# A change to a kernel

A Trainium2 kernel in Tile. Each change is traced through the code before it is run; then its result is given, and at the end why.

## The inputs

The reference program's inputs, by name, type and shape:

~~~text
x: float32 [8, 100, 1024]
ctx_2048: float32 [8, 722, 1024]
L0_attn_Wq: float32 [1024, 1024]
L0_attn_Wk: float32 [1024, 1024]
L0_attn_Wv: float32 [1024, 2048]
L0_attn_Wg: float32 [1024, 2048]
L0_attn_Wo: float32 [2048, 1024]
L0_attn_g_norm_weight: float32 [256]
L0_xattn_wq: float32 [1024, 2048]
L0_xattn_wk: float32 [1024, 512]
L0_xattn_wv: float32 [1024, 512]
L0_xattn_wo: float32 [2048, 1024]
L0_xattn_wk_ctx: float32 [1024, 512]
L0_xattn_wv_ctx: float32 [1024, 512]
L0_xattn_q_norm_w: float32 [128]
L0_xattn_k_norm_w: float32 [128]
L0_ffn_w_gate: float32 [4096, 1024]
L0_ffn_w_up: float32 [4096, 1024]
L0_ffn_w_down: float32 [1024, 4096]
~~~

## The kernel

This version passes the check below.

~~~python
import math
import concourse.bass as bass
import concourse.tile as tile
from concourse import bass_isa, mybir
from concourse.masks import make_identity
from concourse._compat import with_exitstack
F32 = mybir.dt.float32
FR = mybir.dt.float32r
AF = mybir.ActivationFunctionType
ALU = mybir.AluOpType
PSUM = bass.MemoryType.PSUM
DRAM = bass.MemoryType.DRAM
RED = bass_isa.ReduceOp
P = 128
B, T, D = 8, 100, 1024
NB = 4
N = NB * T
KT = D // P
QT = KT // 2
SC, SH = 722, 362
SN = [SH, SC - SH]
NC = 7
ORDER = (6, 5, 0, 1, 2, 3, 4)
C5 = SC - 5 * P
R6 = SC + T - 6 * P
T6 = T - R6
N6 = 4 * R6
NH1 = 8
NKV = 4
NHID = 32
GRP = 4
UNITS = NHID // 2
NE = 6
LAST = 3
CUT = 4 * T
NEG = -1.0e30
LN_EXP = "natural_log_exp_and_others"
@with_exitstack
def decoder_layer(ctx, tc, xT, cT, w1, wo1, w2, wo2, wc, w3, wd, gw, qw, kw, trig, dec, mask, out):
    nc = tc.nc
    def sbuf(name, bufs, side=None):
        return tc.tile_pool(name=name, bufs=bufs, side=side, reuse_waits="tile")
    cp = ctx.enter_context(sbuf("const", 1))
    wp = ctx.enter_context(sbuf("wp", 1))
    dr = ctx.enter_context(tc.tile_pool(name="dr", bufs=1, space=DRAM))
    ps = ctx.enter_context(tc.tile_pool(name="ps", bufs=1, space=PSUM))
    banks = {"a": 3, "s": 4, "v": 1}
    def bank(tag):
        return ps.tile([P, 512], F32, tag=tag, name=tag, bufs=banks[tag])
    def f32(ap):
        return ap.bitcast(F32)
    def bt(ap):
        return ap.rearrange("p (b t) -> p b t", b=NB)
    def split(dst, src):
        split2(dst[:, 0], dst[:, 1], src)
    def split2(hi, lo, src):
        nc.scalar.copy(hi, src)
        nc.vector.tensor_tensor(lo, src, f32(hi), ALU.subtract)
    def load_w(src):
        st = wp.tile([P, KT * P], F32, tag="wst", name="wst", bufs=3)
        nc.sync.dma_start(out=st, in_=src)
        w = wp.tile([P, 2, KT * P], FR, tag="w", name="w", bufs=4)
        split(w, st)
        return w
    def load_ws(i):
        w = wp.tile([P, 2, KT * P], FR, tag="w", name="w", bufs=4)
        nc.sync.dma_start(out=f32(w), in_=f32(wcd[i]))
        return w
    def mm3(acc, lh, ll, rh, rl, start, stop):
        nc.tensor.matmul(acc, lh, rh, start=start, stop=False)
        nc.tensor.matmul(acc, lh, rl, start=False, stop=False)
        nc.tensor.matmul(acc, ll, rh, start=False, stop=stop)
    def mmw(acc, w, k, rh, rl, start, stop):
        c = slice(k * P, (k + 1) * P)
        mm3(acc, w[:, 0, c], w[:, 1, c], rh, rl, start, stop)
    turn = [0]
    def acc_tag():
        turn[0] += 1
        return "aaasss"[turn[0] % 6]
    def proj(w, z, n=N, tag="a"):
        acc = bank(tag)[:, :n]
        for k in range(KT):
            t = z[k // QT]
            mmw(acc, w, k, t[:, 0, k % QT, :n], t[:, 1, k % QT, :n], k == 0, k == KT - 1)
        return acc
    def ln_exp():
        tc.keep_in_program_order(nc.scalar.preload_act_table_set(LN_EXP))
    def inv_root(pool, ss, eps, n=N):
        r = pool.tile([P, n], F32, tag="r0", name="r0")
        nc.scalar.activation(r, ss, AF.Ln, bias=eps)
        nc.scalar.activation(r, r, AF.Exp, scale=-0.5)
        q = pool.tile([P, n], F32, tag="r1", name="r1")
        nc.scalar.activation(q, r, AF.Square)
        nc.vector.scalar_tensor_tensor(q, ss, eps, q, ALU.add, ALU.mult)
        nc.vector.scalar_tensor_tensor(q, q, 3.0, r, ALU.subtract, ALU.mult)
        return q
    def all_red(pool, x, tag, op=RED.add):
        y = pool.tile([P, N], F32, tag=tag, name=tag)
        nc.gpsimd.partition_all_reduce(y, x, P, op)
        return y
    def rope(pool, acc, cosw, sinw, tag="t1"):
        t1 = pool.tile([P, N], F32, tag=tag, name=tag)
        t2 = pool.tile([P, N], F32, tag="t2", name="t2")
        a = bt(acc)
        h = P // 2
        nc.vector.tensor_tensor(bt(t1), a, cosw[:, None, :].to_broadcast([P, NB, T]), ALU.mult)
        nc.vector.tensor_tensor(bt(t2[0:h]), a[h:P], sinw[h:P, None, :].to_broadcast([h, NB, T]), ALU.mult)
        nc.vector.tensor_tensor(bt(t2[h:P]), a[0:h], sinw[0:h, None, :].to_broadcast([h, NB, T]), ALU.mult)
        nc.vector.tensor_tensor(t1, t1, t2, ALU.add)
        return t1
    def tokens_first(pool, acc):
        vt = pool.tile([P, N], F32, tag="vt", name="vt", bufs=1)
        nc.scalar.copy(vt, acc)
        tr = bank("s")
        for b in range(NB):
            nc.tensor.transpose(tr[0:T, b * P:(b + 1) * P], vt[:, b * T:(b + 1) * T], ident)
        return tr[0:T]
    o1d = dr.tile([NH1, P, 2, 2, 2, N], FR, name="o1d")
    qd = dr.tile([NKV, 4, P, B, 2, T], FR, name="qd")
    kd = dr.tile([NKV, P, B, 2, T], FR, name="kd")
    vd = dr.tile([NKV, T, B, 2, P], FR, name="vd")
    o2d = dr.tile([B, P, NKV, 4, 2, T], FR, name="o2d")
    zd = dr.tile([2, P, KT, N], F32, name="zd")
    zd2 = dr.tile([2, P, KT, N], F32, name="zd2")
    wcd = dr.tile([2 * NKV, P, 2, KT * P], FR, name="wcd")
    bigpool = sbuf("big", 2 * KT // QT)
    bp = bigpool.__enter__()
    def big(shape):
        return bp.tile(shape, FR, tag="big", name="big")
    ident = cp.tile([P, P], F32, name="ident")
    make_identity(nc, ident)
    onem = cp.tile([P, P], F32, name="onem")
    nc.vector.memset(onem, 1.0 / D)
    onem7 = cp.tile([P, P], F32, name="onem7")
    nc.vector.memset(onem7, 1.0 / (D - P))
    def const(v, name):
        t = cp.tile([P, 1], F32, name=name)
        nc.vector.memset(t, v)
        return t
    eps_ln = const(1e-5, "eps_ln")
    eps_o = const(256e-5, "eps_o")
    eps_k = const(128e-6, "eps_k")
    rks = []
    for i in range(2):
        rk = cp.tile([P, 6], F32, name=f"rk{i}")
        nc.vector.memset(rk, 1.0)
        rks.append(rk)
    msk = cp.tile([P, 2, T], F32, name="msk")
    wts = cp.tile([P, 4], F32, name="wts")
    gws = cp.tile([P, 2], F32, name="gws")
    kws = cp.tile([P, 1], F32, name="kws")
    tq = cp.tile([P, 2, T], F32, name="tq")
    tk = cp.tile([P, 2, T], F32, name="tk")
    def load_constants(p):
        trg = p.tile([P, 4, T], F32, name="trg", bufs=1)
        dcy = p.tile([T, NH1, T], F32, name="dcy", bufs=1)
        nc.sync.dma_start(out=trg, in_=trig)
        nc.sync.dma_start(out=dcy, in_=dec)
        nc.sync.dma_start(out=msk, in_=mask)
        nc.sync.dma_start(out=wts[:, 0:2], in_=gw)
        nc.sync.dma_start(out=wts[:, 2:3], in_=qw)
        nc.sync.dma_start(out=wts[:, 3:4], in_=kw)
        nc.vector.tensor_scalar(gws, wts[:, 0:2], -8.0, None, ALU.mult)
        nc.vector.tensor_scalar(kws, wts[:, 3:4], -0.5 * math.sqrt(P), None, ALU.mult)
        nc.vector.tensor_scalar(tq, trg[:, 2:4], wts[:, 2:3], None, ALU.mult)
        nc.vector.tensor_scalar(tk, trg[:, 2:4], wts[:, 3:4], None, ALU.mult)
        return trg, dcy
    def out_proj(half, w, load_o, res, yp, ybufs, p, make_z, dst, after=None):
        og = load_o(half)
        y = yp.tile([P, KT, N], F32, tag="y", name="y", bufs=ybufs)
        s1 = p.tile([P, N], F32, tag="s1", name="s1", bufs=2)
        first = 4 if half == 0 else 1
        for ms in [range(first)] + [[m] for m in range(first, KT)]:
            accs = [bank(("aaasaaaa", "sssaaass")[half][m])[:, :N] for m in ms]
            for c in range(2):
                for m, acc in zip(ms, accs):
                    wt = load_w(w[m, c])
                    for k in range(KT):
                        kt = c * KT + k
                        rh, rl = og(kt)
                        a = acc if len(rh.shape) == 2 else bt(acc)
                        mmw(a, wt, k, rh, rl, kt == 0, kt == 2 * KT - 1)
            for m, acc in zip(ms, accs):
                rs = yp.tile([P, N], F32, tag="rs", name="rs", bufs=2)
                nc.sync.dma_start(out=rs, in_=res[half, :, m])
                if half == 1 and m == KT - 1:
                    early = norm_early(y, s1, onem7, p, KT - 1)
                    nc.vector.tensor_tensor(rs, rs, early[0], ALU.subtract)
                nc.vector.tensor_tensor(y[:, m], acc, rs, ALU.add)
                if half == 0 or m < KT - 1:
                    add_up(s1, y, m)
        z = make_z(half)
        if half == 0:
            norm(y, s1, p, lambda m: dst[half, :, m], z)
        else:
            norm_late(y, early, p, KT - 1, lambda m: dst[half, :, m], z)
        if after is not None:
            after(half, y)
        return z
    def add_up(s1, y, m):
        if m > 0:
            nc.vector.tensor_tensor(s1, y[:, 0] if m == 1 else s1, y[:, m], ALU.add)
    def squares(y, p, ms):
        s2 = None
        for m in ms:
            sq = p.tile([P, y.shape[2]], F32, tag="sq", name="sq", bufs=2)
            nc.scalar.activation(sq, y[:, m], AF.Square)
            if s2 is None:
                s2 = sq
            else:
                s3 = p.tile([P, y.shape[2]], F32, tag="s2", name="s2", bufs=2)
                nc.vector.tensor_tensor(s3, s2, sq, ALU.add)
                s2 = s3
        return s2
    def scaled(y, r, dst, z=None):
        for m in range(KT):
            nc.vector.scalar_tensor_tensor(y[:, m], y[:, m], -0.5, r, ALU.mult, ALU.mult)
            if z is not None:
                split(z[m // QT][:, :, m % QT], y[:, m])
            nc.sync.dma_start(out=dst(m), in_=y[:, m])
    def norm(y, s1, p, dst, z=None):
        n = y.shape[2]
        mean = bank("s")[:, :n]
        nc.tensor.matmul(mean, onem, s1, start=True, stop=True)
        for m in range(KT):
            nc.vector.tensor_tensor(y[:, m], y[:, m], mean, ALU.subtract)
        var = bank("v")[:, :n]
        nc.tensor.matmul(var, onem, squares(y, p, range(KT)), start=True, stop=True)
        vs = p.tile([P, n], F32, tag="vs", name="vs")
        nc.scalar.copy(vs, var)
        r = inv_root(p, vs, eps_ln, n)
        scaled(y, r, dst, z)
    def norm_early(y, s1, ones, p, ne):
        n = y.shape[2]
        mean = bank("s")[:, :n]
        nc.tensor.matmul(mean, ones, s1, start=True, stop=True)
        for m in range(ne):
            nc.vector.tensor_tensor(y[:, m], y[:, m], mean, ALU.subtract)
        var = bank("v")[:, :n]
        nc.tensor.matmul(var, onem, squares(y, p, range(ne)), start=True, stop=False)
        return mean, var
    def norm_late(y, early, p, ne, dst, z=None):
        n = y.shape[2]
        late = range(ne, KT)
        delta = bank("s")[:, :n]
        for m in late:
            nc.tensor.matmul(delta, onem, y[:, m], start=m == ne, stop=m == KT - 1)
        for m in late:
            nc.tensor.matmul(early[1], onem, squares(y, p, [m]), start=False, stop=m == KT - 1)
        vs = p.tile([P, n], F32, tag="vs", name="vs")
        nc.scalar.activation(vs, delta, AF.Square)
        nc.vector.tensor_tensor(vs, early[1], vs, ALU.subtract)
        r = inv_root(p, vs, eps_ln, n)
        for m in range(KT):
            nc.vector.tensor_tensor(y[:, m], y[:, m], delta, ALU.subtract)
        scaled(y, r, dst, z)
    with sbuf("l1", 2) as p:
        x = []
        for half in range(2):
            z = [big([P, 2, QT, N]) for _ in range(2)]
            if half == 0:
                w0 = load_w(w1[0, 0])
            for k in range(0, KT, 2):
                xs = p.tile([P, 2, N], F32, tag="xs", name="xs", bufs=4)
                nc.sync.dma_start(out=xs, in_=xT[half, :, k:k + 2])
                for i in range(2):
                    split(z[k // QT][:, :, k % QT + i], xs[:, i])
            if half == 0:
                trg, dcy = load_constants(p)
            x.append(z)
        for h in range(NH1):
            qk = [[None, None], [None, None]]
            for i in range(2):
                w = w0 if h == 0 and i == 0 else load_w(w1[h, i])
                for half in range(2):
                    t = rope(p, proj(w, x[half]), trg[:, 2 * i], trg[:, 2 * i + 1], f"qk{i}")
                    qk[i][half] = t
            v = [[None, None], [None, None]]
            for blk in range(2):
                w = load_w(w1[h, 2 + blk])
                for half in range(2):
                    tr = tokens_first(p, proj(w, x[half]))
                    vv = p.tile([T, NB * P], F32, tag=f"v{blk}", name="vv")
                    nc.scalar.copy(vv, tr)
                    v[half][blk] = vv
            oo, sq = [[None, None], [None, None]], [[None, None], [None, None]]
            for half in range(2):
                q, k = qk[0][half], qk[1][half]
                pf = p.tile([T, NB, T], F32, tag="pf", name="pf")
                s = bt(bank("v")[0:T, :N])
                for b in range(NB):
                    e = slice(b * T, (b + 1) * T)
                    nc.tensor.matmul(s[:, b], k[:, e], q[:, e], start=True, stop=True)
                nc.vector.tensor_tensor(pf, s, dcy[:, h, None, :].to_broadcast([T, NB, T]), ALU.mult)
                for blk in range(2):
                    vv = v[half][blk]
                    ot = p.tile([P, N], F32, tag=f"ot{blk}", name="ot")
                    o = bank("s")[:, :N]
                    for b in range(NB):
                        nc.tensor.matmul(bt(o)[:, b], vv[:, b * P:(b + 1) * P], pf[:, b], start=True, stop=True)
                    nc.scalar.copy(ot, o)
                    s_ = p.tile([P, N], F32, tag=f"sq{blk}", name="sq")
                    nc.scalar.activation(s_, ot, AF.Square)
                    oo[half][blk] = ot
                    sq[half][blk] = s_
                nc.vector.tensor_tensor(sq[half][0], sq[half][0], sq[half][1], ALU.add)
            w = load_w(wc[h])
            nc.sync.dma_start(out=f32(wcd[h]), in_=f32(w))
            wg = [load_w(w1[h, 4 + blk]) for blk in range(2)]
            g = [[None, None], [None, None]]
            for half in range(2):
                for blk in range(2):
                    gs = p.tile([P, N], F32, tag=f"g{blk}", name="gs")
                    nc.scalar.activation(gs, proj(wg[blk], x[half]), AF.Silu)
                    g[half][blk] = gs
            ln_exp()
            for half in range(2):
                r = inv_root(p, all_red(p, sq[half][0], "ss"), eps_o)
                for blk in range(2):
                    t = oo[half][blk]
                    nc.vector.scalar_tensor_tensor(t, t, gws[:, blk:blk + 1], r, ALU.mult, ALU.mult)
                    nc.vector.tensor_tensor(t, t, g[half][blk], ALU.mult)
                    of = p.tile([P, 2, N], FR, tag="of", name="of")
                    split(of, t)
                    nc.sync.dma_start(out=f32(o1d[h, :, half, blk]), in_=f32(of))
    def load_o1(half):
        t = [big([P, 2, 2, 2, N]) for _ in range(4)]
        for h in range(NH1):
            nc.sync.dma_start(out=f32(t[h // 2][:, h % 2]), in_=f32(o1d[h, :, half]))
        return lambda k: (t[k // 4][:, k // 2 % 2, k % 2, 0], t[k // 4][:, k // 2 % 2, k % 2, 1])
    z1pool = sbuf("z1", 4)
    z1p = z1pool.__enter__()
    with sbuf("ln1", 1) as p:
        z1 = [out_proj(half, wo1, load_o1, xT, p, 2, p, lambda _: [z1p.tile([P, 2, QT, N], FR, tag="z", name="z")
                                                                 for _ in range(2)], zd) for half in range(2)]
    kapool = sbuf("ka", 2, "right")
    ka = kapool.__enter__()
    with sbuf("l2", 2) as p:
        for kv in range(NKV):
            for i0, i1 in ((0, 4), (4, 6)) if kv == 0 else ((0, 2), (2, 4), (4, 6)):
                ws = [load_w(w2[kv, i]) for i in range(i0, i1)]
                for half in range(2):
                    bs = slice(half * NB, (half + 1) * NB)
                    for i in range(i0, i1):
                        acc = proj(ws[i - i0], z1[half], tag=acc_tag())
                        if i == 5:
                            tr = tokens_first(p, acc).rearrange("p (b d) -> p b d", b=NB)
                            vs = p.tile([T, NB, 2, P], FR, tag="vs", name="vs", bufs=1)
                            split2(vs[:, :, 0], vs[:, :, 1], tr)
                            nc.sync.dma_start(out=f32(vd[kv, :, bs]), in_=f32(vs))
                            continue
                        sq = p.tile([P, N], F32, tag="sq", name="sq")
                        nc.scalar.activation(sq, acc, AF.Square)
                        ss = all_red(p, sq, "ss")
                        tb = tq if i < 4 else tk
                        t = rope(p, acc, tb[:, 0], tb[:, 1])
                        r = inv_root(p, ss, eps_k)
                        nc.vector.scalar_tensor_tensor(
                            t, t, -0.5 if i < 4 else -0.5 * math.sqrt(P), r, ALU.mult, ALU.mult)
                        d = p.tile([P, NB, 2, T], FR, tag="d", name="d", bufs=3)
                        split2(d[:, :, 0], d[:, :, 1], bt(t))
                        nc.sync.dma_start(out=f32(qd[kv, i, :, bs] if i < 4 else kd[kv, :, bs]), in_=f32(d))
    z1pool.__exit__(None, None, None)
    y2pool = sbuf("y2", 1)
    y2p = y2pool.__enter__()
    with sbuf("cx", 2) as p, sbuf("c1", 1) as p1:
        for b in range(B):
            cz = []
            for hf in range(2):
                n = SN[hf]
                z = [big([P, 2, QT, SH]) for _ in range(2)]
                for k in range(0, KT, 2):
                    cs = wp.tile([P, KT * P], F32, tag="wst", name="cs", bufs=3)
                    cs = cs[:, :2 * n].rearrange("p (k n) -> p k n", k=2)
                    nc.sync.dma_start(out=cs, in_=cT[b, :, k:k + 2, hf * SH:hf * SH + n])
                    split(z[k // QT][:, :, k % QT:k % QT + 2, :n], cs)
                cz.append(z)
            for kv in range(NKV):
                kall = ka.tile([P, 2, SC + T], FR, tag="kall", name="kall")
                nc.sync.dma_start(out=f32(kall[:, :, SC:]), in_=f32(kd[kv, :, b]))
                vall = p.tile([P, NC, 2, P], FR, tag="vall", name="vall")
                nc.sync.dma_start(out=f32(vall[C5:P, 5]), in_=f32(vd[kv, 0:P - C5, b]))
                nc.sync.dma_start(out=f32(vall[0:R6, 6]), in_=f32(vd[kv, P - C5:T, b]))
                q = p.tile([P, 4, 2, T], FR, tag="q", name="q")
                nc.sync.dma_start(out=f32(q).rearrange("p h l t -> p h (l t)"),
                                  in_=f32(qd[kv, :, :, b]).rearrange("h p l t -> p h (l t)"))
                wk, wv = load_ws(2 * kv), load_ws(2 * kv + 1)
                sq = ka.tile([P, SC], F32, tag="ksq", name="ksq", bufs=1)
                ss = ka.tile([P, 6 * P], F32, tag="kss", name="kss", bufs=1)
                nc.gpsimd.memset(ss[:, SC:], 1.0)
                for hf in range(2):
                    n, at = SN[hf], slice(hf * SH, hf * SH + SN[hf])
                    acc = proj(wk, cz[hf], n)
                    nc.scalar.activation(sq[:, at], acc, AF.Square)
                    nc.gpsimd.partition_all_reduce(ss[:, at], sq[:, at], P, RED.add)
                    nc.scalar.activation(kall[:, 0, at], acc, AF.Copy, scale=kws)
                    nc.vector.scalar_tensor_tensor(kall[:, 1, at], acc, kws, f32(kall[:, 0, at]), ALU.mult, ALU.subtract)
                vt = p.tile([P, SC], F32, bufs=1, tag="cvt", name="cvt")
                for hf in range(2):
                    nc.scalar.copy(vt[:, hf * SH:hf * SH + SN[hf]], proj(wv, cz[hf], SN[hf]))
                for c0, c1, rows in ((0, 3, P), (3, 5, P), (5, 6, C5)):
                    tr = bank("s")
                    for c in range(c0, c1):
                        nc.tensor.transpose(tr[0:rows, (c - c0) * P:(c - c0 + 1) * P], vt[:, c * P:c * P + rows], ident)
                    src = tr[0:rows, 0:(c1 - c0) * P].rearrange("p (c d) -> p c d", d=P)
                    split2(vall[0:rows, c0:c1, 0], vall[0:rows, c0:c1, 1], src)
                row = dr.tile([6, P], F32, tag="row", name="row", bufs=2)
                nc.sync.dma_start(out=row.rearrange("c p -> (c p)")[None, :], in_=ss[0:1])
                rr = p.tile([P, 6], F32, tag="rr", name="rr")
                with nc.allow_non_contiguous_dma("a row turned into a column"):
                    nc.sync.dma_start(out=rr, in_=row.rearrange("c p -> p c"))
                r0 = p.tile([P, 6], F32, tag="rr0", name="rr0")
                nc.scalar.activation(r0, rr, AF.Ln, bias=eps_k)
                nc.scalar.activation(r0, r0, AF.Exp, scale=-0.5)
                r1 = p.tile([P, 6], F32, tag="rr1", name="rr1")
                nc.vector.tensor_tensor(r1, r0, r0, ALU.mult)
                nc.vector.scalar_tensor_tensor(r1, rr, eps_k, r1, ALU.add, ALU.mult)
                rk = rks[kv % 2]
                nc.vector.scalar_tensor_tensor(rk[:, 0:5], r1[:, 0:5], 3.0, r0[:, 0:5], ALU.subtract, ALU.mult)
                nc.vector.scalar_tensor_tensor(rk[0:C5, 5:6], r1[0:C5, 5:6], 3.0, r0[0:C5, 5:6], ALU.subtract, ALU.mult)
                s = p1.tile([P, NC, N], F32, tag="s", name="s")
                mx = p.tile([P, N], F32, tag="mx", name="mx")
                def part(ap, c):
                    ap = bt(ap)
                    return ap[0:R6, :, T6:] if c == 6 else ap
                for j, c in enumerate(ORDER):
                    rows, n, t0 = (R6, N6, T6) if c == 6 else (P, N, 0)
                    sp = bank("s")[0:rows, :n]
                    kh, kl = (kall[:, i, c * P:c * P + rows] for i in range(2))
                    mm3(bt(sp), kh, kl, q[:, :, 0, t0:], q[:, :, 1, t0:], True, True)
                    sc = s[0:rows, j, :n]
                    if c >= 5:
                        nc.vector.scalar_tensor_tensor(
                            bt(sc), bt(sp), rk[:, 5:6] if c == 5 else 1.0,
                            msk[0:rows, c - 5, None, t0:].to_broadcast([rows, 4, T - t0]), ALU.mult, ALU.add)
                    else:
                        nc.scalar.activation(sc, sp, AF.Copy, scale=rk[:, c:c + 1])
                        nc.vector.tensor_tensor(mx, s[:, 1] if j == 2 else mx, sc, ALU.max)
                    if j == 2:
                        m6 = part(mx, 6)
                        nc.vector.tensor_tensor(m6, m6, bt(s[0:R6, 0, :N6]), ALU.max)
                mb = all_red(p, mx, "mb", RED.max)
                ph = p1.tile([P, NC, N], FR, tag="ph", name="ph")
                pl = p1.tile([P, NC, N], FR, tag="pl", name="pl")
                sm = p.tile([P, N], F32, tag="mx", name="sm")
                for j0, j1 in ((0, 1), (1, 3), (3, 5), (5, 7)):
                    if j0 == 0:
                        e = s[0:R6, 0, :N6]
                        nc.vector.tensor_tensor(bt(e), bt(e), part(mb, 6), ALU.subtract)
                        hl = ph[0:R6, 0, :N6], pl[0:R6, 0, :N6]
                    else:
                        e = s[:, j0:j1]
                        nc.vector.tensor_tensor(e, e, mb[:, None, :].to_broadcast([P, j1 - j0, N]), ALU.subtract)
                        hl = ph[:, j0:j1], pl[:, j0:j1]
                    nc.scalar.activation(e, e, AF.Exp)
                    split2(*hl, e)
                    for j in range(max(j0, 2), j1):
                        nc.vector.tensor_tensor(sm, s[:, 1] if j == 2 else sm, s[:, j], ALU.add)
                    if j0 == 1:
                        s6 = part(sm, 6)
                        nc.vector.tensor_tensor(s6, s6, bt(s[0:R6, 0, :N6]), ALU.add)
                sb = all_red(p, sm, "mb")
                ov = bank("v")[:, :N]
                for j in (1, 0, 2, 3, 4, 5, 6):
                    c = ORDER[j]
                    rows, n = (R6, N6) if c == 6 else (P, N)
                    o = bt(ov)[:, :, T6:] if c == 6 else bt(ov)
                    mm3(o, vall[0:rows, c, 0], vall[0:rows, c, 1], bt(ph[0:rows, j, :n]), bt(pl[0:rows, j, :n]),
                        j == 1, j == NC - 1)
                r = p.tile([P, N], F32, bufs=1, tag="r0", name="r0")
                nc.scalar.activation(r, sb, AF.Ln)
                nc.scalar.activation(r, r, AF.Exp, scale=-1.0)
                nc.vector.tensor_tensor(sb, sb, r, ALU.mult)
                nc.vector.scalar_tensor_tensor(r, sb, 2.0, r, ALU.subtract, ALU.mult)
                of = p.tile([P, N], F32, bufs=1, tag="ofs", name="ofs")
                nc.vector.scalar_tensor_tensor(of, ov, -1.0, r, ALU.mult, ALU.mult)
                oh = p.tile([P, 4, 2, T], FR, bufs=1, tag="oh", name="oh")
                split2(oh[:, :, 0], oh[:, :, 1], bt(of))
                nc.sync.dma_start(out=f32(o2d[b, :, kv]), in_=f32(oh))
    def load_o2(half):
        t = [big([P, NB, 4, 2, T]) for _ in range(NKV)]
        for g in range(NKV):
            nc.sync.dma_start(
                out=f32(t[g]).rearrange("p b h l t -> p b (h l t)"),
                in_=f32(o2d[half * NB:(half + 1) * NB, :, g]).rearrange("b p h l t -> p b (h l t)"))
        return lambda k: (t[k // 4][:, :, k % 4, 0], t[k // 4][:, :, k % 4, 1])
    kapool.__exit__(None, None, None)
    fp = ctx.enter_context(sbuf("fp", 1, "right"))
    z2pool = sbuf("z2", 1, "right")
    z2p = z2pool.__enter__()
    zb, ys = {}, []
    def z_tile(name):
        return z2p.tile([P, 2, QT, N], FR, tag=name, name=name)
    def temp(bufs=8):
        return fp.tile([P, N], F32, tag="s", name="s", bufs=bufs)
    zz = fp.tile([P, 2, 2, QT, N], FR, tag="y2", name="zz")
    def make_z2(half):
        if half == 0:
            return [z_tile("b11"), zz[:, 0]]
        return [zz[:, 1], z_tile("b22")]
    def mix(dst, pairs):
        for j, (a, b, op) in enumerate(pairs):
            if not isinstance(a, bass.AP):
                rs = y2p.tile([P, N], F32, tag="rs", name="rs", bufs=2)
                nc.sync.dma_start(out=rs, in_=zd2[0, :, a])
                a = rs
            t = y2p.tile([P, N], F32, tag="mix", name="mix")
            nc.vector.tensor_tensor(t, a, b, op)
            split(dst[:, :, j], t)
    def after2(half, y):
        ys.append(y)
        if half == 0:
            zb["b21-b11"] = z_tile("b21-b11")
            mix(zb["b21-b11"], [(y[:, QT + j], y[:, j], ALU.subtract) for j in range(QT)])
    def mix_all(y):
        js = range(QT)
        for name, pairs in (("b11+b22", [(j, y[:, QT + j], ALU.add) for j in js]),
                            ("b12-b22", [(y[:, j], y[:, QT + j], ALU.subtract) for j in js]),
                            ("b21+b22", [(QT + j, y[:, QT + j], ALU.add) for j in js]),
                            ("b11+b12", [(j, y[:, j], ALU.add) for j in js])):
            zb[name] = big([P, 2, QT, N])
            mix(zb[name], pairs)
    with sbuf("lnp2", 1) as p:
        z2 = [out_proj(half, wo2, load_o2, zd, y2p, 1, p, make_z2, zd2, after2) for half in range(2)]
    zb["b11"], zb["b22"] = z2[0][0], z2[1][1]
    ring = [0]
    def next_bank():
        ring[0] += 1
        return bank("aaassssv"[ring[0] % 8])[:, :N]
    H = QT * P
    def load_raw(src):
        st = wp.tile([P, KT * P], F32, tag="wst", name="wst", bufs=3)
        nc.sync.dma_start(out=st, in_=src)
        return st
    def w_pair(*ops):
        w = wp.tile([P, 2, KT * P], FR, tag="w", name="w", bufs=4)
        for c, (x, y, op, keep) in enumerate(ops):
            t = x
            if y is not None:
                t = fp.tile([P, H], F32, tag="as", name="as") if keep else x
                nc.vector.tensor_tensor(t, x, y, op)
            e = slice(c * H, (c + 1) * H)
            split2(w[:, 0, e], w[:, 1, e], t)
        return w
    def first_pair(i, part, r1=None):
        r1 = load_raw(w3[i + 1, part]) if r1 is None else r1
        a21, a22 = r1[:, :H], r1[:, H:]
        return w_pair((a21, a22, ALU.add, True), (a22, None, None, True))
    def seven(i, part, t0=None):
        r0, r1 = load_raw(w3[i, part]), load_raw(w3[i + 1, part])
        a11, a12, a21, a22 = r0[:, :H], r0[:, H:], r1[:, :H], r1[:, H:]
        t0 = first_pair(i, part, r1) if t0 is None else t0
        t1 = w_pair((a11, a22, ALU.add, True), (a11, None, None, True))
        t2 = w_pair((a12, a22, ALU.subtract, True), (a21, a11, ALU.subtract, False))
        t3 = w_pair((a11, a12, ALU.add, False))
        def prod(w, c, z):
            acc = next_bank()
            for k in range(QT):
                e = slice(c * H + k * P, c * H + (k + 1) * P)
                mm3(acc, w[:, 0, e], w[:, 1, e], zb[z][:, 0, k], zb[z][:, 1, k], k == 0, k == QT - 1)
            return acc
        def copied(acc):
            t = temp()
            nc.scalar.copy(t, acc)
            return t
        def add(t, x, y, op=ALU.add):
            nc.vector.tensor_tensor(t, x, y, op)
        s2 = copied(prod(t0, 0, "b11"))
        s4 = copied(prod(t0, 1, "b21-b11"))
        add(s2, s2, s4)
        s1 = copied(prod(t1, 0, "b11+b22"))
        add(s1, s1, s4)
        add(s4, s1, s2, ALU.subtract)
        s3 = copied(prod(t1, 1, "b12-b22"))
        add(s4, s4, s3)
        add(s1, s1, prod(t2, 0, "b21+b22"))
        add(s4, s4, prod(t2, 1, "b11+b12"))
        m5 = prod(t3, 0, "b22")
        add(s1, s1, m5, ALU.subtract)
        add(s3, s3, m5)
        return s1, s3, s2, s4
    ws = [[load_w(w3[i, part]) for part in range(2)] for i in range(2)]
    gs = []
    for half in range(2):
        for i in range(2):
            ag, au = (proj(w, z2[half], tag=acc_tag()) for w in ws[i])
            t = temp()
            nc.scalar.activation(t, ag, AF.Silu)
            nc.vector.tensor_tensor(t, t, au, ALU.mult)
            gs.append(t)
    t0s = [first_pair(2, part) for part in range(2)]
    mix_all(ys[1])
    y2pool.__exit__(None, None, None)
    with sbuf("ff", 1) as p:
        def new_hid():
            return [p.tile([P, 2, 2 * N], FR, tag="hd", name="hd", bufs=4) for _ in range(2)]
        def gate(i, t0=None):
            g = seven(i, 0, t0)
            for t in g:
                nc.scalar.activation(t, t, AF.Silu)
            return g
        def hidden(i, g, t0=None, make=new_hid):
            u = seven(i, 1, t0)
            hid = make()
            for n, (a, b) in enumerate(zip(g, u)):
                nc.vector.tensor_tensor(a, a, b, ALU.mult)
                split(hid[n // 2][:, :, n % 2 * N:(n % 2 + 1) * N], a)
            return hid
        def load_wd(u, mq):
            return load_w(wd[u, mq])
        def into_y2(ws, hid, m, a, e):
            acc = bank(acc_tag())[:, :e - a]
            for k, h in enumerate(hid):
                mmw(acc, ws[k // 2], m % QT * 2 + k % 2, h[:, 0, a:e], h[:, 1, a:e], k == 0, k == len(hid) - 1)
            nc.vector.tensor_tensor(y2[:, m, a:e], y2[:, m, a:e], acc, ALU.add)
        def down(units, hid):
            for mq in range(2):
                ws = [load_wd(u, mq) for u in units]
                for m in range(mq * QT, (mq + 1) * QT):
                    for half in range(2):
                        into_y2(ws, hid, m, half * N, (half + 1) * N)
        hid = new_hid()
        for n, t in enumerate(gs):
            split(hid[n % 2][:, :, n // 2 * N:(n // 2 + 1) * N], t)
        y2 = fp.tile([P, KT, 2 * N], F32, tag="y2", name="y2")
        for half in range(2):
            nc.sync.dma_start(out=y2[:, :, half * N:(half + 1) * N], in_=zd2[half])
        g = gate(2, t0s[0])
        hid += hidden(2, g, t0s[1])
        units = [0, 1]
        for u in range(2, UNITS - 1):
            g = gate(2 * u)
            if len(units) == 2 or u == UNITS - LAST + 1:
                down(units, hid)
                units, hid = [], []
            hid += hidden(2 * u, g)
            units.append(u)
        def last_hid():
            z2pool.__exit__(None, None, None)
            lp = ctx.enter_context(sbuf("last", 1, "right"))
            return [lp.tile([P, 2, 2 * N], FR, tag=f"hd{i}", name="hd") for i in range(2)]
        g = gate(2 * UNITS - 2)
        hid += hidden(2 * UNITS - 2, g, make=last_hid)
        units.append(UNITS - 1)
        ln_exp()
        ws = [[load_wd(u, mq) for u in units] for mq in range(2)]
        with sbuf("ln3", 2, "right") as lnp:
            ones6 = lnp.tile([P, P], F32, tag="ones6", name="ones6", bufs=1)
            nc.vector.memset(ones6, 1.0 / (NE * P))
            for a, e in ((0, CUT), (CUT, 2 * N)):
                s1 = lnp.tile([P, e - a], F32, tag="s1", name="s1", bufs=2)
                y = y2[:, :, a:e]
                for m in range(KT):
                    if a > 0 and m >= NE:
                        if m == NE:
                            early = norm_early(y, s1, ones6, lnp, NE)
                        nc.vector.tensor_tensor(y[:, m], y[:, m], early[0], ALU.subtract)
                    into_y2(ws[m // QT], hid, m, a, e)
                    if a == 0 or m < NE:
                        add_up(s1, y, m)
                if a == 0:
                    norm(y, s1, lnp, lambda m: out[:, m, a:e])
                else:
                    norm_late(y, early, lnp, NE, lambda m: out[:, m, a:e])
    bigpool.__exit__(None, None, None)
def _chunks(w, n):
    import numpy as np
    K, M = w.shape
    a = w.reshape(K // (n * P), n, P, M // P, P)
    return np.ascontiguousarray(a.transpose(3, 0, 2, 1, 4)).reshape(M // P, K // (n * P), P, n * P)
def _constants():
    import numpy as np
    inv = 1.0 / 10000.0 ** (np.arange(0, P, 2, dtype=np.float32) / np.float32(P))
    fr = np.arange(T, dtype=np.float32)[:, None] * inv.astype(np.float32)[None, :]
    cos, sin = np.cos(fr).T, np.sin(fr).T
    c = np.concatenate([cos, cos], 0)
    s = np.concatenate([sin, -sin], 0)
    sc = np.float32(P ** -0.5)
    trig = np.stack([c * sc, s * sc, c, s], 1).astype(np.float32)
    gamma = 1.0 - np.exp2(-5.0 - np.arange(NH1, dtype=np.float64))
    i = np.arange(T)
    diff = i[None, :] - i[:, None]
    d = np.where(diff[None] >= 0, np.exp2(np.log2(gamma)[:, None, None] * np.maximum(diff, 0)[None]), 0.0)
    dec = np.ascontiguousarray(d.transpose(1, 0, 2)).astype(np.float32)
    own = np.where(diff < 0, np.float32(NEG), np.float32(0.0)).astype(np.float32)
    mask = np.zeros((P, 2, T), np.float32)
    mask[C5:, 0] = own[:P - C5]
    mask[:R6, 1] = own[P - C5:]
    return trig, dec, mask
def kernel(**inputs):
    import numpy as np
    import concourse.bacc as bacc
    from concourse.bass_utils import run_bass_kernel_spmd as run
    a = {k: np.asarray(v) for k, v in inputs.items()}
    xT = a["x"].reshape(2, N, KT, P).transpose(0, 3, 2, 1)
    cT = a["ctx_2048"].reshape(B, SC, KT, P).transpose(0, 3, 2, 1)
    q, k, v, g = (_chunks(a["L0_attn_W" + c], KT)[:, 0] for c in "qkvg")
    w1 = np.concatenate([q[:, None], k[:, None], v.reshape(NH1, 2, P, -1), g.reshape(NH1, 2, P, -1)], 1)
    wo1 = _chunks(a["L0_attn_Wo"], KT)
    q, k, v = (_chunks(a["L0_xattn_w" + c], KT)[:, 0] for c in "qkv")
    w2 = np.concatenate([q.reshape(NKV, 4, P, -1), k[:, None], v[:, None]], 1)
    wo2 = _chunks(a["L0_xattn_wo"], KT)
    k, v = (_chunks(a["L0_xattn_w%s_ctx" % c], KT)[:, 0] for c in "kv")
    wc = np.stack([k, v], 1).reshape(2 * NKV, P, -1)
    g, u = (_chunks(a["L0_ffn_w_" + c].T, KT)[:, 0] for c in ("gate", "up"))
    w3 = np.stack([g, u], 1)
    wd = _chunks(a["L0_ffn_w_down"].T, 2).reshape(2, QT, UNITS, P, 2 * P).transpose(2, 0, 3, 1, 4)
    wd = wd.reshape(UNITS, 2, P, KT * P)
    gw = a["L0_attn_g_norm_weight"].reshape(2, P).T
    qw = a["L0_xattn_q_norm_w"].reshape(P, 1)
    kw = a["L0_xattn_k_norm_w"].reshape(P, 1)
    trig, dec, mask = _constants()
    ins = dict(xT=xT, cT=cT, w1=w1, wo1=wo1, w2=w2, wo2=wo2, wc=wc, w3=w3, wd=wd, gw=gw, qw=qw, kw=kw,
               trig=trig, dec=dec, mask=mask)
    nc = bacc.Bacc("TRN2", target_bir_lowering=False, num_devices=1)
    arrays, args = {}, []
    for name, arr in ins.items():
        arr = np.ascontiguousarray(arr)
        arrays["in_" + name] = arr
        args.append(nc.dram_tensor("in_" + name, arr.shape, mybir.dt.from_np(arr.dtype), kind="ExternalInput").ap())
    args.append(nc.dram_tensor("out_y", (P, KT, 2 * N), F32, kind="ExternalOutput").ap())
    with tile.TileContext(nc, schedule_with_timeline_sim=True) as tc:
        decoder_layer(tc, *args)
    r = run(nc, [arrays], core_ids=[0])
    y = np.asarray(r.results[0]["out_y"])
    return np.ascontiguousarray(y.reshape(P, KT, B, T).transpose(2, 3, 1, 0)).reshape(B, T, D)
~~~

## The check

Each version is built for the chip and then run in the instruction-level simulator with its race detector on. The run must end, and the outputs must be finite and agree with the reference within bounds. A version can fail by a data race, a semaphore race, a deadlock, NaN or inf, wrong values, a read of memory that it has not written, or a refusal by the build. The simulator fills memory that was never written with NaN and refuses most reads of bytes that still belong to an earlier tile. Tile gives a tile its slot at its first write; tiles of one tag take their slots in the order in which the code first writes them, while other ready work may be reordered; a deadlock over slots is found when the kernel is built. The race detector takes semaphore waits and drains, with what follows from them, as order. Queue order serves between TensorE's matmuls and transposes, except in the row-tile case below; on another engine it does not order a compute instruction's write after an earlier compute instruction's read, whatever the distance. It also counts as data races, when nothing orders them, two engines on one PSUM bank and 32-partition quadrant, reads included; two matmuls from different row tiles of one tiling mode into one bank and quadrant; and two Pool instructions in which different Q7 cores both read or both write the same 16 partitions, the cores being counted from each operand's start partition. A wait on an engine's compute instruction covers its earlier compute instructions. Most reads of SBUF or PSUM bytes last written under another tensor's name are refused, padding included.

## Change 1, to the kernel above

~~~diff
--- before.py
+++ after.py
@@ -32,7 +32,7 @@
 UNITS = NHID // 2
 NE = 6
 LAST = 3
-CUT = 4 * T
+CUT = 5 * T
 NEG = -1.0e30
 LN_EXP = "natural_log_exp_and_others"
 @with_exitstack
@@ -630,7 +630,7 @@
         units = [0, 1]
         for u in range(2, UNITS - 1):
             g = gate(2 * u)
-            if len(units) == 2 or u == UNITS - LAST + 1:
+            if len(units) == 2 or u == UNITS - LAST:
                 down(units, hid)
                 units, hid = [], []
             hid += hidden(2 * u, g)
~~~

### Trace

1. The diff, hunk by hunk.
 - `CUT = 4 * T` becomes `5 * T`. The last phase's column ranges change from (0,400),(400,800) to (0,500),(500,800). This touches the `ln3` tiles `s1`, `sq`, `s2`, `vs`, `r0`, `r1`, the banks "a", "s", "v", and slices of `y2`, `hid` and `out`.
 - The flush test `u == UNITS - LAST + 1` (14) becomes `u == UNITS - LAST` (13). This changes which units share a `down`, and so the lists `units` and `hid`, tag "hd" (4 slots) and tag "w" (4 slots).

2. Widths with CUT = 500. `bank(acc_tag())[:, :e - a]` takes 500 of 512 fp32, which is 2000 B of a 2 KiB bank. The Trainium skill's PSUM page allows one matmul up to 512 fp32 columns. `h[:, 0, a:e]` lies inside 2N = 800. `mean`, `var` and `delta` are 500 or 300 wide, with n read from `y.shape[2]`. Every column of `out` is still written once. Legal.

3. Does the wider `ln3` still fit? Six tags with two buffers each hold 500*4 = 2000 B, or 2048 padded: 12*2048 = 24576, plus `ones6` 512, gives 25088. "last" holds two tiles of 2*800*4 = 6400, so 12800. Sum: 37888 B on the right side. Before that, `z2pool` held `b11`, `b22` and `b21-b11` there, at 2*4*400*4 = 12800 each, 38400 B, beside the same `fp`, `wp`, `big` and "ff". `last_hid` closes `z2pool` first. 37888 < 38400, so it closes.

4. The unit loop, `range(2, 15)`.
 - u=2: len 2, `down([0,1])`, units [2]. u=3: [2,3]. u=4: flush.
 - Middle, u=8: flush [6,7], units [8].
 - u=12: flush [10,11], units [12].
 - u=13, before: no flush, units [12,13]; u=14 flushes by length, leaving [14]; the end has [14,15].
 - u=13, after: 13 == 16-3 flushes [12] alone, units [13]. u=14: length 1 and 14 != 13, units [13,14]. The end appends 15: [13,14,15].
 Each unit is still added once, so the sums are complete.

5. `down([12], hid)` with two `hid` tiles: k is 0..1 and `ws[k // 2]` is `ws[0]`. In range. For the final list, `hid` has six tiles: 13 and 14 fill the four "hd" slots, and unit 15 uses `hd0`/`hd1` of "last". Unit 13's tiles are first written after `down([12])`, and unit 14's take the slots released by unit 12. `make()` runs after `seven`, so the last z2 reads precede the pool's exit in code. The hidden tiles close.

6. Do the final weights fit their slots? `ws = [[load_wd(u, mq) for u in units] for mq in range(2)]` now makes 2*3 = 6 tiles. Each comes from `wp.tile(..., tag="w", name="w", bufs=4)`; before the change there were 2*2 = 4. First writes run in code order: mq 0 for 13, 14, 15 and mq 1 for 13 take the four slots. The fifth, `ws[1][1]`, needs the release of `ws[0][0]`.

7. When is `ws[0][0]` released? `into_y2(ws[m // QT], hid, m, a, e)` reads it for m = 0..3 in range (0,500), and again for m = 0..3 in range (500,800). The slot is free only after the second range's four accumulations.

8. Can the second range's m = 0..3 run early, since `ws[0]` is loaded? In the first range m = 4..7 need `ws[1][1]` at k = 2, 3, so their final adds into `y2` cannot happen. The first range's `norm` opens `mean = bank("s")`, whose matmul reads `s1`, which needs `add_up` at m = 7. That "s" tile is therefore never written. In the second range, four consecutive `acc_tag()` results out of the cycle "aaasss" contain at least one "s", because a run of "a" is three long. That "s" tile is first written after `mean` in tag order, so one of those accumulations cannot start, whatever reordering the scheduler does.

9. The cycle: load of `ws[1][1]` → release of `ws[0][0]` → second-range "s" accumulator → `mean` of the first `norm` → m = 4..7 of the first range → `ws[1][1]`. Spare "s" slots do not help, since first-write order holds them back. `wst` with 3 buffers plays no part: each stage is released after its split.

10. Weighing. Widths, PSUM extent, SBUF space, hidden tiles and unit coverage close. The weight slots do not: six live tiles against four slots, with a cycle that holds on every schedule and is found when the kernel is built, before any value is computed. The forecast is a deadlock over tag "w".

Verdict before the run: it deadlocks (chance of passing: 3 in 100).

### Result

The version deadlocked.

~~~text
DeadlockException: Deadlock detected!
Tile w_23787 (needed by I-23788, InstTensorCopy from kernel.py::57) is waiting for a slot of tag 'w' (without tag= or offset=, a tile's tag is its name) of pool 'wp' (bufs=4); all of that tag's slots are held by w_23767, w_23772, w_23777, w_23782.
Tile a_24098 (needed by I-24099, InstMatmult from kernel.py::70) is waiting for a slot of tag 'a' (without tag= or offset=, a tile's tag is its name) of pool 'ps' (bufs=3); all of that tag's slots are held by a_23905, a_23926, a_23947.
If the tiles on a line above must be live at the same time, raise bufs= for their tag or give some of them another tag.
  line 722, in kernel: with tile.TileContext(nc, schedule_with_timeline_sim=True) as tc:
~~~

## Trying a fix

Steps 6 to 9 found it. The message's w_23787 is the fifth final weight tile, `ws[1][1]`; w_23767, w_23772, w_23777 and w_23782 hold the four slots. The line naming a_24098 is the accumulator side of the wait. A repair must supply two more weight homes; the idle "big" slots have room.

~~~diff
--- before.py
+++ after.py
@@ -57,8 +57,9 @@
         nc.scalar.copy(hi, src)
         nc.vector.tensor_tensor(lo, src, f32(hi), ALU.subtract)
-    def load_w(src):
+    def load_w(src, w=None):
         st = wp.tile([P, KT * P], F32, tag="wst", name="wst", bufs=3)
         nc.sync.dma_start(out=st, in_=src)
-        w = wp.tile([P, 2, KT * P], FR, tag="w", name="w", bufs=4)
+        if w is None:
+            w = wp.tile([P, 2, KT * P], FR, tag="w", name="w", bufs=4)
         split(w, st)
         return w
@@ -644,5 +645,6 @@
         units.append(UNITS - 1)
         ln_exp()
-        ws = [[load_wd(u, mq) for u in units] for mq in range(2)]
+        ws = [[load_wd(u, 0) for u in units],
+              [load_wd(units[0], 1)] + [load_w(wd[u, 1], big([P, 2, KT * P])) for u in units[1:]]]
         with sbuf("ln3", 2, "right") as lnp:
             ones6 = lnp.tile([P, P], F32, tag="ones6", name="ones6", bufs=1)
~~~

Four final weight tiles stay in "w" and two go to "big", so all six can live together. A weight tile takes 8192 B of a 12800 B slot, so no pool grows. The two slots come free after the last `seven` reads its `zb` mixes, and that does not depend on these loads. The remaining risk is a fault hidden behind the deadlock, such as the tight 37888 B against 38400 B or a wait on the 500-column accumulators. Chance of passing: 89 in 100.

The patched version passed the check.

The pass confirms that six final weight tiles live together, four in "w" and two in "big", with `CUT = 5 * T` and the flush at 13 kept; the patched version was not run on a chip. The patch cures the fault for the check. Its only new wait is that the two "big" tiles must follow the last reads of slots that the `zb` mixes held. The try said that a repair must supply two more weight homes, which is too strong: by the printed code, loading the weights again for each column range would also break the cycle, because `ws[0][0]` would then be released after m = 3 of the first range. That repair was not run. The "big" slots are also not idle until the last `seven` has read the mixes.

## Why change 1 failed

A tag has a fixed number of slots, and a slot frees only after the last access to its tile; the number comes from the code's `bufs=4` and the message. Here the second range's last reads of `ws[0]` sit behind first-range work that needs all of `ws[1]`, so the tiles that both column ranges read must all fit at once. Before the change two final units gave 2*2 = 4 tiles, exactly the slots of "w"; the flush at 13 leaves three final units, so 2*3 = 6. `CUT = 5 * T` does not change that count and is not the cause.

On a chip. The build stops while the instructions are being ordered, so no program exists and nothing reaches a chip.

The trace in hindsight. Steps 6 to 9 decided it, and they hold. Recounted with the 2048 B that step 3 allows for each 2000 B tile, step 3 gives 25088 + 12800 = 37888 < 38400. Tile pads to 32 B in a partition, so 2016 B is enough and the sum is 37504; the conclusion of step 3 is the same. Step 4's units end as [13,14,15].

Step 8 argued from an "s" accumulator of the second range, while the message reports the wait at an "a" bank. By the id count, the second range's m = 0..2 are likely "s" and m = 3 is likely "a". The order of "s" tiles behind `mean` holds beside it by the tag rule, though the message does not name it.

The pass of the patched version, with `CUT = 5 * T` and the flush at 13 kept, settles the doubts on widths, space and hidden tiles in the simulator.

To carry over. When a change to a flush condition lengthens the last batch, recount the tiles allocated at once from that list against the tag's `bufs`. Then check whether the earliest of them is read again in a later pass that sits behind work needing the tile that waits.
